# A change to a kernel

A Trainium2 kernel in raw Bass. Each change is traced through the code before it is run; then its result is given, and at the end why.

## The inputs

From the reference program:

~~~python
kernel_name = 'mk_macaron_d1_jaxref_r4_37a46c'
_drawn_inputs = setup_inputs
def setup_inputs(seed: int=0):
    np.random.seed(seed)
    _w = jnp.asarray
    def _L0_attn_setup():
        import jax, jax.numpy as jnp
        import numpy as np
        H = 16
        def _split_heads(t):
            B, N, D = t.shape
            return t.reshape(B, N, H, D // H).transpose(0, 2, 1, 3)
        key = jax.random.key(seed)
        ks = jax.random.split(key, 9)
        B, N, D = (4, 1024, 256)
        mk = lambda k, shape: jax.random.normal(k, shape, dtype=jnp.float32) * 0.02
        return {'x': jax.random.normal(ks[0], (B, N, D), dtype=jnp.float32), 'Wq': mk(ks[1], (D, D)), 'bq': mk(ks[2], (D,)), 'Wk': mk(ks[3], (D, D)), 'bk': mk(ks[4], (D,)), 'Wv': mk(ks[5], (D, D)), 'bv': mk(ks[6], (D,)), 'Wo': mk(ks[7], (D, D)), 'bo': mk(ks[8], (D,))}
    _L0_attn_in = _L0_attn_setup()
    def _L0_ffn_setup():
        import jax, jax.numpy as jnp
        import numpy as np
        E = 8
        K = 2
        CF = 1.25
        key = jax.random.key(seed)
        kx, kr, kg, ku, kd = jax.random.split(key, 5)
        D, F = (256, 1024)
        x = jax.random.normal(kx, (4, 512, D), dtype=jnp.float32)
        router_w = 0.02 * jax.random.normal(kr, (E, D), dtype=jnp.float32)
        wg = jax.random.normal(kg, (E, D, F), dtype=jnp.float32) / np.sqrt(D)
        wu = jax.random.normal(ku, (E, D, F), dtype=jnp.float32) / np.sqrt(D)
        wd = jax.random.normal(kd, (E, F, D), dtype=jnp.float32) / np.sqrt(F)
        return {'x': x, 'router_w': router_w, 'wg': wg, 'wu': wu, 'wd': wd}
    _L0_ffn_in = _L0_ffn_setup()
    _d = {'L0_attn_x': _L0_attn_in['x'], 'L0_attn_Wq': _L0_attn_in['Wq'], 'L0_attn_bq': _L0_attn_in['bq'], 'L0_attn_Wk': _L0_attn_in['Wk'], 'L0_attn_bk': _L0_attn_in['bk'], 'L0_attn_Wv': _L0_attn_in['Wv'], 'L0_attn_bv': _L0_attn_in['bv'], 'L0_attn_Wo': _L0_attn_in['Wo'], 'L0_attn_bo': _L0_attn_in['bo'], 'L0_ffn_router_w': _L0_ffn_in['router_w'], 'L0_ffn_wg': _L0_ffn_in['wg'], 'L0_ffn_wu': _L0_ffn_in['wu'], 'L0_ffn_wd': _L0_ffn_in['wd']}
    _x0 = _d['L0_attn_x']
    _d['L0_attn_x'] = jax.random.normal(jax.random.fold_in(jax.random.key(seed), 1), (4, 2048, 256), dtype=_x0.dtype)
    del _x0
    return _d
def setup_inputs(seed=0):
    import zlib
    import numpy as np
    out = dict(_drawn_inputs(seed))
    spreads = {}
    factors = {'L0_attn_Wq': 26.057,
     'L0_attn_bq': 200.0,
     'L0_attn_Wv': 8.0,
     'L0_attn_bv': 5.917,
     'L0_attn_Wo': 6.276}
    for name, (base, spread) in spreads.items():
        noise = np.random.default_rng([zlib.crc32(name.encode()), seed]).standard_normal(out[name].shape)
        drawn = base * np.exp(spread * noise) if base else spread * noise
        out[name] = jnp.asarray(drawn.astype(out[name].dtype))
    for name, factor in factors.items():
        out[name] = (out[name] * factor).astype(out[name].dtype)
    return out
~~~

## The kernel

This version passes the check below. Parts that the changes do not touch are left out, as marked.

~~~python
import concourse.bass as bass
from concourse import mybir
from contextlib import ExitStack
from collections import namedtuple
def macaron_block(nc, x, wq, bq, wv, bv, wo, bo, router_w, wg, wu, wd, out):
    f32, f16, b16, i32, u32 = (mybir.dt.float32, mybir.dt.float16, mybir.dt.bfloat16,
                               mybir.dt.int32, mybir.dt.uint32)
    ALU, ACT, AX = mybir.AluOpType, mybir.ActivationFunctionType, mybir.AxisListType
    add, sub, mult = ALU.add, ALU.subtract, ALU.mult
    P = 128
    B, SEQ, D = x.shape
    N = B * SEQ
    E, _, F = wg.shape
    C = int(1.25 * N / E)
    NT = N // P
    KD = D // P
    FT = F // P
    H = 16
    DH = D // H
    HS = float((DH ** 0.5) ** -0.25)
    QTOP = 2.0 ** 14
    BT = SEQ // P
    QUADS = BT // 4
    ST = C // P
    CH = 4
    CW = C // CH
    HB = 4
    UNITS = FT * CH
    G4 = 4
    PAIR = 2 * G4
    STEPS = NT // PAIR
    TC = NT // G4
    LT = 8
    LP = NT // LT
    EPS = 1e-5
    XSCALE = 2.0 ** 10
    WTOP = 13
    LOOP_STEPS = 56
    HSHIFT = 2.0 ** -39
    ROUNDS = 15
    ONE = 1 << 23
    xf = x.rearrange("b n d -> (b n) d")
    of = out.rearrange("b n d -> (b n) d")
    x_v = xf.rearrange("(t p) d -> p t d", p=P)
    o_v = of.rearrange("(t p) d -> p t d", p=P)
    ctx = ExitStack()
    with ctx:
        def sb(name, shape, dt):
            return ctx.enter_context(nc.sbuf_tensor(name, shape, dt))
        def sem(name):
            return ctx.enter_context(nc.semaphore(name))
        bank = [ctx.enter_context(nc.psum_tensor(f"bank{i}", [P, 512], f32)) for i in range(8)]
        rows_d = nc.dram_tensor("rows_d", [N, 2 * D], f16, kind="Internal").ap()
        x1_d = nc.dram_tensor("x1_d", [N, D], f32, kind="Internal").ap()
        rows_v = rows_d.rearrange("(t p) c -> p t c", p=P)
        x1_v = x1_d.rearrange("(t p) d -> p t d", p=P)
        xs = sb("xs", [P, NT, D], f32)
        flat = xs[:, :, :].rearrange("p t d -> p (t d)")
        hcols = FT * C
        hid = flat[:, 0:hcols].bitcast(f16).rearrange("p (a f c) -> p a f c", a=2, f=FT)
        stage = flat[:, hcols:hcols + ST * D].rearrange("p (s d) -> p s d", s=ST)
        rows = sb("rows", [P, 2, G4, 2 * D], f16)
# ... lines 63 to 69 stand in the diff
        ident = sb("ident", [P, P], f32)
        sel8 = sb("sel8", [P, E], f32)
        same_e = sb("same_e", [P, P], f32)
        before_e = sb("before_e", [P, P], f32)
        edesc = sb("edesc", [P, E], f32)
        mhalf = sb("mhalf", [P, G4], f32)
        slot_a = sb("slot_a", [P, P, LT], b16)
        slot_b = sb("slot_b", [P, ST], f32)
        digit_f = sb("digit_f", [P, ROUNDS + 1], f32)
        cand_f = sb("cand_f", [P, ROUNDS + 1, 4], f32)
        cand_i = sb("cand_i", [P, ROUNDS + 1, 4], i32)
        rw8 = sb("rw8", [E, D], f32)
        rwa = sb("rwa", [P, 2], f32)
        rws = sb("rws", [P, 8], f32)
        rwh = sb("rwh", [E, 2, D], f16)
        rwT = sb("rwT", [P, 2, KD, E], f16)
        lg = sb("lg", [P, NT, E], f32)
        t1 = sb("t1", [P, NT, E], f32)
        t2 = sb("t2", [P, NT, E], f32)
        t3 = sb("t3", [P, NT, E], f32)
        v1 = sb("v1", [P, NT], f32)
        v2 = sb("v2", [P, NT], f32)
        wT = sb("wT", [P, 4 * P], f32)
        kT = sb("kT", [P, 4 * P], f32)
        rT = sb("rT", [P, 4 * P], f32)
        cand = sb("cand", [P, 3, 4], i32)
        flags = sb("flags", [P, 3], f32)
        digit = sb("digit", [P, 1], f32)
        digit_at = sb("digit_at", [P, 1], i32)
        cnt = sb("cnt", [P, 3], f32)
        am4 = sb("am4", [P, 3, 4], f32)
        sc_all = sb("sc_all", [P, E, 6], f32)
        tot = sb("tot", [P, 4], f32)
        pos_a = sb("pos_a", [P, E, NT], b16)
        pos_b = sb("pos_b", [P, E, NT], b16)
        val = sb("val", [P, E, NT, 5], b16)
        hot_a = sb("hot_a", [P, 2, P, LT], b16)
        hot_b = sb("hot_b", [P, 2, LT, ST], b16)
        hot_v = sb("hot_v", [P, 2, LT, 5, ST], b16)
        id_next = sb("id_next", [P, ST], u32)
        id_cur = sb("id_cur", [P, ST], u32)
        w_next = sb("w_next", [P, ST], f32)
        w_tmp = sb("w_tmp", [P, ST], f32)
        w_fac = sb("w_fac", [P, ST], f32)
        lst = sb("lst", [P, 5 * ST], f32)
        v3 = sb("v3", [P, NT], f32)
        v4 = sb("v4", [P, NT], f32)
        raw_gu = sb("raw_gu", [P, 2, KD * F], f32)
        raw_d = sb("raw_d", [P, KD * F], f32)
        raw = [raw_gu[:, 0, :], raw_gu[:, 1, :], raw_d[:, :]]
        wgu = [sb(f"w16_{m}", [P, 2, KD, F], f16) for m in "gu"]
        wdn = sb("w16_d", [P, 2, FT, D], f16)
        am = sb("am", [P, 3], f32)
        am_top = sb("am_top", [3, 1], f32)
        sc_next = sb("sc_next", [P, 6], f32)
        sc_cur = sb("sc_cur", [P, 6], f32)
        gat = sb("gat", [P, ST, 2 * D], f16)
        xT = sb("xT", [P, 2 * KD, C], f16)
        unit_buf = sb("unit_buf", [P, G4 * 2 * D], f32)
        reached = xn[:, 0, 0:2, :].rearrange("p t d -> p (t d)")
        act_s = unit_buf[:, 0:2 * CW].rearrange("p (b c) -> p b c", b=2)
        h32 = unit_buf[:, 2 * CW:(2 + HB) * CW].rearrange("p (b c) -> p b c", b=HB)
        wq32 = sb("wq32", [P, KD, D], f32)
        wv32 = sb("wv32", [P, KD, D], f32)
        wo32 = sb("wo32", [P, KD, D], f32)
        wq16 = sb("wq16", [P, 2, KD, D], f16)
        bq32 = sb("bq32", [2, D], f32)
        bq_part = kT[0:2, KD * P:KD * P + D].bitcast(f16).rearrange("p (a d) -> p a d", a=2)
        bq16 = sb("bq16", [2, D], f16)
        bq_max = sb("bq_max", [2, 1], f32)
        bq_one = sb("bq_one", [2, P], f16)
        bo_b = sb("bo_b", [P, D], f32)
        bv_p = sb("bv_p", [P, KD], f32)
        same_h = sb("same_h", [P, P], f32)
        sel_h = sb("sel_h", [P, P // DH], f32)
        ones = sb("ones", [P, 1], f16)
        qb = gat[:, :, :].rearrange("p s c -> p (s c)")[:, 0:4 * G4 * D].bitcast(f32).rearrange(
            "p (b t d) -> p b t d", b=2, t=G4)
        ekb = xT[:, :, :].rearrange("p k c -> p (k c)")[:, 0:4 * G4 * D].bitcast(f32).rearrange(
            "p (b t d) -> p b t d", b=2, t=G4)
# ... lines 150 to 161 left out
        mx2 = sb("mx2", [P, 5], f32)
        m2_top_s = sb("m2_top_s", [1, 1], f32)
# ... lines 164 to 205 left out
        at_names = ("x1_in stat rstd xn hi lo q cent ex qs qhi qlo ekhi eklo gt gt_out "
                    "out x2 ctx ctm a m_amax m_max m_scale m_hi m_lo dstep").split()
        at = namedtuple("AttentionSems", at_names)(*(sem(f"at_{n}") for n in at_names))
# ... lines 209 to 215 left out
        def scales(ch, v, a, s, inv):
            ch.step(v.tensor_scalar_max(s, a, 2.0 ** -20))
            ch.step(v.tensor_scalar(s.bitcast(i32), s.bitcast(i32), 0x7F800000, None, ALU.bitwise_and))
            ch.step(v.tensor_scalar(s.bitcast(i32), s.bitcast(i32), -1.0, float((254 + WTOP) * ONE), mult, add))
            ch.step(v.tensor_scalar(inv.bitcast(i32), s.bitcast(i32), -1.0, float(254 * ONE), mult, add))
# ... lines 221 to 236 left out
        def bc(ap, axis, n):
# ... lines 238 to 240 left out
            return ap.to_broadcast(shape)
# ... lines 242 to 284 left out
        def _(pool):
            gs = Chain(pool, s_gstep)
            gs.mark(pool.memset(ident[:, :], 0.0))
            gs.step(pool.memset(ident16[:, :], 0.0))
            for m in (ident, ident16):
# ... lines 290 to 416 left out
        def _(sp):
            sp.dma_start(rw8[:, :], router_w).then_inc(s_rwld, 16)
            sp.dma_start(wq32[:, :, :], wq.rearrange("(k p) d -> p k d", p=P)).then_inc(s_rwld, 16)
            sp.dma_start(bq32[:, :], bq.unsqueeze(0).to_broadcast([2, D])).then_inc(s_rwld, 16)
# ... lines 421 to 469 left out
            for dst, src in ((wv32[:, :, :], wv.rearrange("(k p) d -> p k d", p=P)),
                             (wo32[:, :, :], wo.rearrange("(k p) d -> p k d", p=P)),
                             (bo_b[:, :], bo.unsqueeze(0).to_broadcast([P, D]))):
# ... lines 473 to 541 left out
        def _(act):
# ... lines 543 to 673 left out
            def m2_hi(m):
                act.wait_ge(at.m_scale, m + 1)
                act.activation(m2h[:, 0], m2f, ACT.Copy, scale=mx2[:, 2:3]).then_inc(at.m_hi, 1)
# ... lines 677 to 708 left out
        def _(dve):
            bs = Chain(dve, s_boot)
            dve.wait_ge(s_gstep, 4)
            bs.step(dve.tensor_reduce(sel8[:, :], ident[:, :].rearrange("p (t e) -> p e t", e=E), AX.X, add))
# ... lines 713 to 716 left out
            bx.mark(dve.tensor_reduce(rwa[:, 1:2], wq32[:, :, :].rearrange("p k d -> p (k d)"), AX.X, ALU.max,
                                      apply_absolute_value=True))
            bx.step(dve.tensor_reduce(bq_max[:, :], bq32[:, :], AX.X, ALU.max, apply_absolute_value=True))
            bx.step(dve.tensor_tensor(rwa[0:2, 1:2], rwa[0:2, 1:2], bq_max[:, :], ALU.max))
            bs.step(dve.tensor_reduce(rwa[0:E, 0:1], rw8[:, :], AX.X, ALU.max, apply_absolute_value=True))
            def router(n):
                if n == 0:
                    dve.wait_ge(s_bootpe, 1)
                    bs.step(dve.tensor_reduce(rw_top[:, :], bank[6][0:2, 0:P], AX.X, ALU.max))
                    dve.wait_ge(s_bootpe, 2)
                    scales(bx, dve, bank[6][:, P:P + 2], rws[:, 0:2], rws[:, 2:4])
# ... lines 728 to 735 left out
            def attention_constants():
# ... lines 737 to 739 left out
                bs.step(dve.tensor_scalar(bq_part[:, 1], bq_part[:, 1], ident[0:2, 1:2], None, mult))
                bs.mark(dve.scalar_tensor_tensor(bq16[:, :], bq_part[:, 0], ident[0:2, 0:1], bq_part[:, 1], mult, add))
                bs.mark(dve.memset(ones[:, :], 1.0))
                bs.mark(dve.memset(bq_one[:, :], XSCALE))
                bs.step(dve.tensor_reduce(sel_h[:, :], ident[:, :].rearrange("p (h d) -> p h d", d=DH), AX.X, add))
                bs.step(dve.tensor_copy(same_h[:, :].rearrange("p (h d) -> p h d", d=DH), bc(sel_h[:, :], 2, DH)))
            def weight_amax(S, m, n, i):
# ... lines 747 to 749 left out
                ch = dve.tensor_reduce(am4[:, m, i:i + 1], raw[m][:, i * q:(i + 1) * q], AX.X, ALU.max,
                                       apply_absolute_value=True)
                return ch
            def weight_top(S, n):
                dve.wait_ge(S.amax_all, 2 * n + 1)
                dve.tensor_reduce(am_top[:, :], bank[7][0:3, 0:P], AX.X, ALU.max).then_inc(S.amax_ready, 1)
            def weight_scales(S, ch, n):
# ... lines 757 to 759 left out
                else:
                    dve.wait_ge(S.amax_all, 2 * n + 2)
                    scales(ch, dve, bank[7][:, P:P + 3], sc_next[:, 0:3], sc_next[:, 3:6])
# ... lines 763 to 767 left out
            def ffn_in(S, ch, wait_x, head, beside):
                def stats(i, r):
# ... lines 770 to 775 left out
                    for g in range(G4):
                        ch.mark(dve.bn_aggr(mv[:, r, g, :], bst[:, r, g, :]))
                    ch.wait()
                    dve.tensor_scalar(rstd[:, r, :], mv[:, r, :, 1], EPS, XSCALE ** -2, add, mult).then_inc(S.stat_ready, 1)
                def norm(i, r):
# ... lines 781 to 783 left out
                    for g in range(G4):
                        last = dve.tensor_scalar(xn[:, r, g, :], tiles(xs, t + g, 1)[:, 0], mv[:, r, g, 0:1],
# ... lines 786 to 807 left out
            def route(S, ch):
                def top_two(h):
# ... lines 810 to 813 left out
                    ch.step(dve.tensor_reduce(m1, lgs, AX.X, ALU.max))
# ... lines 815 to 817 left out
                    ch.step(dve.tensor_reduce(m2, mask, AX.X, ALU.max))
# ... lines 819 to 821 left out
                    ch.step(dve.tensor_reduce(m1, ex, AX.X, add))
                    ch.mark(dve.tensor_reduce(m3, rest, AX.X, ALU.max))
# ... lines 824 to 829 left out
                    ch.mark(dve.tensor_reduce(m2, second, AX.X, ALU.max))
# ... lines 831 to 849 left out
                def rounds(i):
                    for k in range(3):
# ... lines 852 to 858 left out
                        if not S.scaled and not isinstance(i, int):
                            q = KD * F // 4
                            ch.mark(dve.tensor_reduce(am4[:, k, bass.ds(i, 1)], raw[k][:, bass.ds(i * q, q)], AX.X, ALU.max,
# ... lines 862 to 866 left out
                        ch.step(dve.scalar_tensor_tensor(cand[:, (k + 1) % 3, :], col(cand_i, r + 1)[:, 0], digit_at[:, :],
                                                         cand[:, k, 0:1].to_broadcast([P, 4]), ALU.bitwise_or,
# ... lines 869 to 875 left out
                if not S.scaled:
                    ch.wait()
                    dve.tensor_reduce(am[:, :], am4[:, :, :], AX.X, ALU.max).then_inc(S.amax_ready, 1)
# ... lines 879 to 930 left out
            def expert(S, ch, e, last):
# ... lines 932 to 960 left out
                if not last:
                    if not S.scaled:
                        ch.wait()
                        dve.tensor_reduce(am[:, :], am4[:, :, :], AX.X, ALU.max).then_inc(S.amax_ready, 1)
# ... lines 965 to 971 left out
                ffn_in(S, ch, wait_x, head, beside)
                route(S, ch)
                for i in range(LP):
                    list_piece(S, 0, i)
                list_read(S, ch, 0)
                for k in range(4):
                    dve.wait_ge(S.gu_hi, k + 1)
                    split_lo(k % 2, k // 2, S.gu_lo)
                with dve.Fori(0, E - 1) as e:
                    ch.enter(e, 3 + 1 + 3 + (0 if S.scaled else 12 + 4))
                    expert(S, ch, e, False)
                    ch.leave(E - 1)
                expert(S, ch, E - 1, True)
            ch = Chain(dve, at.dstep)
            def attention_start():
                attention_constants()
                dve.wait_ge(s_atw, 16 * 4)
                for k in range(KD):
                    ch.mark(dve.tensor_scalar(mbv[:, k, :], same_h[:, :], bv_p[:, k:k + 1], None, mult))
                dve.wait_ge(at.a, 1)
                ch.step(dve.tensor_scalar(bvo[:, :, :].rearrange("p k d -> p (k d)"), bank[7][:, :], HS, None, mult))
                ch.mark(dve.scalar_tensor_tensor(bvo[:, :, :], bc(bo_b[:, :], 1, KD), 1.0 / (H * HS), bvo[:, :, :], mult, add))
            def stats(b, j):
                q, r = QUADS * b + j, j % 2
                if isinstance(b, int) and b == 0:
                    dve.wait_ge(x1_first, 16 * min(j + 1, 3))
                elif isinstance(b, int) and b == 1:
                    dve.wait_ge(at.x1_in, 16 * (j + 1))
                elif j == 0:
                    dve.wait_ge(at.x1_in, 16 * 2 * QUADS)
                wait_for(dve, at.xn, q - 1)
                for g in range(G4):
                    ch.mark(dve.bn_stats(bst[:, r, g, :], tiles(xs, G4 * q + g, 1)[:, 0]))
                ch.wait()
                settle(dve)
                for g in range(G4):
                    ch.mark(dve.bn_aggr(mv[:, r, g, :], bst[:, r, g, :]))
                ch.wait()
                dve.tensor_scalar(nmean[:, r, :], mv[:, r, :, 0], -1.0, None, mult)
                dve.tensor_scalar(rstd[:, r, :], mv[:, r, :, 1], EPS, XSCALE ** -2, add, mult).then_inc(at.stat, 1)
            def finish(b, j):
                q = QUADS * b + j
                for k in range(2):
                    dve.wait_ge(at.out, 2 * q + k + 1)
                    settle(dve)
                    x_k = tiles(xs, G4 * q + 2 * k, 2)
                    dve.scalar_tensor_tensor(x_k, bank[6 + k][:, :].rearrange("p (t d) -> p t d", t=2), mx2[:, 4:5],
                                             x_k, mult, add).then_inc(at.x2, 1)
            def by_head(ap):
                return ap.rearrange("p (h d) -> p h d", d=DH)
            def heads_of(j):
                return qb[:, j % 2].rearrange("p t (h d) -> p (t h) d", d=DH)
            def center(b, j):
                q, q3 = QUADS * b + j, heads_of(j)
                part = [slice(k * 2 * H, (k + 1) * 2 * H) for k in range(2)]
                for k in range(2):
                    dve.wait_ge(at.q, 2 * q + k + 1)
                    ch.mark(dve.tensor_reduce(qmax[:, part[k]], by_head(bank[2 + k][:, :]), AX.X, ALU.max))
                ch.wait()
                wait_for(dve, at.qlo, q - 1)
                for k in range(2):
                    i = dve.tensor_tensor(q3[:, part[k]], by_head(bank[2 + k][:, :]), bc(qmax[:, part[k]], 2, DH), sub)
                i.then_inc(at.cent, 1)
            def sum_heads(b, j):
                dve.wait_ge(at.ex, QUADS * b + j + 1)
                ch.step(dve.tensor_reduce(qsum, heads_of(j), AX.X, add))
            def soften(b, j):
                q3 = heads_of(j)
                ch.step(dve.reciprocal(qsum, qsum))
                dve.scalar_tensor_tensor(q3, q3, HS * QTOP, bc(qsum, 2, DH), mult, mult).then_inc(at.qs, 1)
            def m2_ctx(m):
                dve.wait_ge(at.ctx, m + 1)
                dve.tensor_tensor(ctm, bank[6][:, 0:KD * P].rearrange("p (k d) -> p k d", k=KD),
                                  bc(same_h[:, :], 1, KD), mult).then_inc(at.ctm, 1)
            def m2_out(m):
                dve.wait_ge(at.a, m + 2)
                for k in range(KD):
                    ch.mark(dve.scalar_tensor_tensor(m2f[:, k, :], bank[7][:, k * D:(k + 1) * D], zr[:, k:k + 1],
                                                     bvo[:, k, :], mult, add))
                ch.wait()
                dve.tensor_reduce(mx2[:, 0:1], m2f, AX.XY, ALU.max, apply_absolute_value=True).then_inc(at.m_amax, 1)
            def m2_top(m):
                dve.wait_ge(at.m_max, 2 * m + 1)
                dve.tensor_reduce(m2_top_s[:, :], bank[1][0:1, 0:P], AX.X, ALU.max).then_inc(at.m_amax, 1)
            def m2_scale(m):
                dve.wait_ge(at.m_max, 2 * m + 2)
                scales(ch, dve, bank[1][:, P:P + 1], mx2[:, 2:3], mx2[:, 3:4])
                dve.tensor_scalar(mx2[:, 4:5], mx2[:, 3:4], 1.0 / QTOP, None, mult).then_inc(at.m_scale, 1)
            def m2_lo(m):
                dve.wait_ge(at.m_hi, m + 1)
                dve.scalar_tensor_tensor(m2h[:, 1], m2f, mx2[:, 2:3], m2h[:, 0], mult, sub).then_inc(at.m_lo, 1)
            def m2_sums(m):
                dve.wait_ge(at.gt, QUADS * (m + 1))
                ch.step(dve.reciprocal(zr[:, :], bank[5][:, 0:KD]))
                ch.mark(dve.tensor_scalar(zr[:, :], zr[:, :], HS, None, mult))
            def body(b, steps):
                for j in steps:
                    far, _, _, now, _, done = quads(b, j)
                    m = b - 1 if in_batches(b - 1) else None
                    if now:
                        center(*now)
                    if m is not None and j == 0:
                        m2_sums(m)
                        m2_ctx(m)
                        m2_out(m)
                    if far:
                        stats(*far)
                    if m is not None and j == 0:
                        m2_top(m)
                    if done and j == 1:
                        finish(done[0], 0)
                    if now:
                        sum_heads(*now)
                    if m is not None and j == 0:
                        m2_scale(m)
                    if now:
                        soften(*now)
                    if m is not None and j == 0:
                        m2_lo(m)
                    if done and j:
                        finish(*done)
            def looped(b, steps):
                if isinstance(b, int):
                    body(b, steps)
                else:
                    ch.enter(b - 1, LOOP_STEPS)
                    body(b, steps)
                    ch.leave(B - 2)
            def attention_end(n):
                if n == 1:
                    finish(B - 2, QUADS - 1)
                if n == 4:
                    m2_sums(B - 1)
                if n in (5, 7, 8, 9, 10):
                    {5: m2_ctx, 7: m2_out, 8: m2_top, 9: m2_scale, 10: m2_lo}[n](B - 1)
                if n >= 14 and n % 2 == 0:
                    finish(B - 1, n // 2 - 7)
            def x_loaded(i, r):
                first = isinstance(i, int) and i == 0
                dve.wait_ge(sems[0].loaded, 16 * (r + 1 if first else i + 2))
            ffn(sems[0], x_loaded, 1, router)
            attention_start()
            batches(dve, looped)
            dve.wait_ge(at.lo, B * QUADS)
            ffn(sems[1], lambda i, r: dve.wait_ge(at.x2, 4 * i + 4 + 2), 5, attention_end)
        @block.tensor
        def _(pe):
            pe.wait_ge(s_gstep, 4)
            pe.wait_ge(s_boot, 4)
            pe.transpose(bank[6][0:2, 0:P], rwa[:, :], ident[:, :]).then_inc(s_bootpe, 1)
            pe.wait_ge(s_boot, 5)
            pe.matmul(bank[6][:, P:P + 2], rw_top[:, :].to_broadcast([2, P]), ident[0:2, 0:2], start=True,
                      stop=True).then_inc(s_bootpe, 1)
            pe.wait_ge(s_boot, 7)
            for a in range(2):
                for k in range(KD):
                    o = (a * KD + k) * E
                    last = pe.transpose(bank16[7][:, o:o + E], rwh[:, a, k * P:(k + 1) * P], ident16[0:E, 0:E])
            last.then_inc(s_bootpe, 1)
            pe.wait_ge(s_boot, 8)
            HALVES = ((0, 0), (0, 1), (1, 0))
            def ffn_in(S, head, beside):
                def turn(q, r):
                    pe.wait_ge(S.lo_ready, q + 1 + 2)
                    for k in range(2):
                        pe.wait_ge(S.turned_ok, 2 * q + k + 1)
                        for t in range(2):
                            for c in range(2 * KD):
                                o = (t * 2 * KD + c) * P
                                i = pe.transpose(bank16[TURN_BANK[k]][:, o:o + P], rows[:, r, 2 * k + t, c * P:(c + 1) * P],
# ... lines 1142 to 1171 left out
            def weight_turn(S, n):
                pe.wait_ge(S.amax_ready, 2 * n + 1)
                pe.transpose(bank[7][0:3, 0:P], am[:, :], ident[:, :]).then_inc(S.amax_all, 1)
            def weight_spread(S, n):
                pe.wait_ge(S.amax_ready, 2 * n + 2)
                pe.matmul(bank[7][:, P:P + 3], am_top[:, :].to_broadcast([3, P]), ident[0:3, 0:3], start=True,
                          stop=True).then_inc(S.amax_all, 1)
            def route(S):
# ... lines 1180 to 1182 left out
                for g in range(G4):
                    last = pe.transpose(bank[3][:, g * P:(g + 1) * P], wT[:, g * P:(g + 1) * P], ident[:, :])
# ... lines 1185 to 1200 left out
                for g in range(G4):
                    last = pe.transpose(back[:, g], rT[:, g * P:(g + 1) * P], ident[:, :])
# ... lines 1203 to 1230 left out
                pe.wait_ge(S.d_lo, 2 * e + 2)
                for s in range(ST):
                    chunk = ((s + 1) * P - 1) // CW
                    pe.wait_ge(S.h_ready, UNITS * e + UNITS - CH + chunk + 1 + HB)
                    pe.wait_ge(S.d_out, ST * e + s + 1)
                    for f in range(FT):
                        for j, (a, w) in enumerate(HALVES):
                            mm = pe.matmul(bank[4 + s % 2][:, 0:D], hid[:, a, f, s * P:(s + 1) * P], wdn[:, w, f, :],
                                           start=(f == 0 and j == 0), stop=(f == FT - 1 and j == 2))
                    mm.then_inc(S.d_ready, 1)
                    if not last and not S.scaled and s == AMAX_TURN:
                        weight_turn(S, n)
                    if not last and not S.scaled and s == AMAX_SPREAD:
                        weight_spread(S, n)
            def ffn(S, head, beside):
                ffn_in(S, head, beside)
                route(S)
                for i in range(LP):
                    list_piece(S, 0, i)
                with pe.Fori(0, E - 1) as e:
                    expert(S, e, False)
                expert(S, E - 1, True)
            def attention_start():
                for k in range(KD):
                    if k == 0:
                        pe.wait_ge(at.dstep, KD)
                    i = pe.matmul(bank[7][:, k * D:(k + 1) * D], mbv[:, k, :], wo32[:, k, :], start=True, stop=True)
                i.then_inc(at.a, 1)
            def queries(b, j, k):
                q = QUADS * b + j
                wait_for(pe, at.cent, q)
                if k == 0:
                    pe.wait_ge(xt_in[j % 2], turned_by((b, j)))
                for t in range(2):
                    for n, (a, w) in enumerate(HALVES):
                        for d in range(KD):
                            i = pe.matmul(bank[2 + k][:, t * D:(t + 1) * D], at_xt[j % 2][:, 2 * k + t, a * KD + d, :],
                                          wq16[:, w, d, :], start=(n == 0 and d == 0), stop=False)
                    i = pe.matmul(bank[2 + k][:, t * D:(t + 1) * D], bq_one[:, :], bq16[:, :], start=False, stop=True)
                i.then_inc(at.q, 1)
            def keys(b, j):
                pe.wait_ge(at.eklo, QUADS * b + j + 1)
                for t in range(G4):
                    for m in range(KD):
                        for n, (a, w) in enumerate(HALVES):
                            pe.matmul(bank[4][:, m * D:(m + 1) * D], at_rows[j][:, t, a * D + m * P:a * D + (m + 1) * P],
                                      ekrow[:, j % 2, t, w * D:(w + 1) * D], start=(j == t == m == n == 0),
                                      stop=(j == QUADS - 1 and t == G4 - 1 and m == KD - 1 and n == 2))
                        for a in range(2):
                            i = pe.matmul(bank[5][:, m:m + 1], ekrow[:, j % 2, t, a * D + m * P:a * D + (m + 1) * P],
                                          ones[:, :], start=(j == t == m == a == 0),
                                          stop=(j == QUADS - 1 and t == G4 - 1 and m == KD - 1 and a == 1))
                i.then_inc(at.gt, 1)
            def finish(b, j):
                q = QUADS * b + j
                if j == 0:
                    pe.wait_ge(at.m_lo, b + 1)
                pe.wait_ge(qt_in[j % 2], turned_by((b, j)))
                for k in range(2):
                    if j:
                        pe.wait_ge(at.x2, 2 * q + k - 1 + 2)
                    for t in range(2):
                        for n, (a, w) in enumerate(HALVES):
                            for d in range(KD):
                                i = pe.matmul(bank[6 + k][:, t * D:(t + 1) * D], qT[:, G4 * j + 2 * k + t, a * KD + d, :],
                                              m2h[:, w, d, :], start=(n == 0 and d == 0), stop=(n == 2 and d == KD - 1))
                    i.then_inc(at.out, 1)
            def m2_ctx(m):
                pe.wait_ge(at.gt_out, m + 1)
                pe.wait_ge(at.x2, 2 * QUADS * m - 1 + 2)
                for n in range(KD):
                    for k in range(KD):
                        i = pe.matmul(bank[6][:, n * P:(n + 1) * P], wv32[:, k, n * P:(n + 1) * P],
                                      gt_s[:, k, n * P:(n + 1) * P], start=(k == 0), stop=(k == KD - 1))
                i.then_inc(at.ctx, 1)
            def m2_out(m):
                pe.wait_ge(at.ctm, m + 1)
                pe.wait_ge(at.x2, 2 * QUADS * m + 2)
                for k in range(KD):
                    i = pe.matmul(bank[7][:, k * D:(k + 1) * D], ctm[:, k, :], wo32[:, k, :], start=True, stop=True)
                i.then_inc(at.a, 1)
            def m2_turn(m):
                pe.wait_ge(at.m_amax, 2 * m + 1)
                pe.transpose(bank[1][0:1, 0:P], mx2[:, 0:1], ident[:, :]).then_inc(at.m_max, 1)
            def m2_spread(m):
                pe.wait_ge(at.m_amax, 2 * m + 2)
                pe.matmul(bank[1][:, P:P + 1], m2_top_s[:, :].to_broadcast([1, P]), ident[0:1, 0:1], start=True,
                          stop=True).then_inc(at.m_max, 1)
            def body(b, steps):
                for j in steps:
                    _, _, turned, _, past, done = quads(b, j)
                    if j == 0 and in_batches(b - 1):
                        m2_out(b - 1)
                    if done and j:
                        finish(done[0], j if j > 1 else 0)
                    if turned:
                        queries(*turned, 0)
                    if j == 0 and in_batches(b - 1):
                        m2_turn(b - 1)
                    if turned:
                        queries(*turned, 1)
                    if j == 0 and in_batches(b - 1):
                        m2_spread(b - 1)
                    if done and j == 1:
                        finish(*done)
                    if past:
                        keys(*past)
                    if j == QUADS - 1 and in_batches(b):
                        m2_ctx(b)
            def attention_end(n):
                if n == -1:
                    finish(B - 2, QUADS - 1)
                    keys(B - 1, QUADS - 1)
                if n == 0:
                    m2_ctx(B - 1)
                if n == 1:
                    m2_out(B - 1)
                if n == 2:
                    m2_turn(B - 1)
                if n == 3:
                    m2_spread(B - 1)
                if n >= 4:
                    finish(B - 1, n - 4)
            ffn(sems[0], 0, nothing)
            attention_start()
            batches(pe, body)
            pe.wait_ge(at.cent, B * QUADS)
            attention_end(-1)
            ffn(sems[1], 3, attention_end)
_INS = ['L0_attn_x', 'L0_attn_Wq', 'L0_attn_bq', 'L0_attn_Wv', 'L0_attn_bv', 'L0_attn_Wo', 'L0_attn_bo',
        'L0_ffn_router_w', 'L0_ffn_wg', 'L0_ffn_wu', 'L0_ffn_wd']
def kernel(**inputs):
    import numpy as _np
    import concourse.bacc as _bacc
    from concourse import mybir as _mybir
    from concourse.bass_utils import run_bass_kernel_spmd as _run
    nc = _bacc.Bacc("TRN2", target_bir_lowering=False, num_devices=1)
    arrays, args = {}, []
    for name in _INS:
        a = _np.ascontiguousarray(inputs[name])
        arrays[f"in_{name}"] = a
        args.append(nc.dram_tensor(f"in_{name}", a.shape, _mybir.dt.from_np(a.dtype), kind="ExternalInput").ap())
    x = arrays["in_L0_attn_x"]
    out = nc.dram_tensor("out_x", x.shape, _mybir.dt.from_np(x.dtype), kind="ExternalOutput").ap()
    macaron_block(nc, *args, out)
    r = _run(nc, [arrays], core_ids=[0])
    return r.results[0]["out_x"]
~~~

## The check

Each version is built for the chip and then run in the instruction-level simulator with its race detector on. The run must end, and the outputs must be finite and agree with the reference within bounds. A version can fail by a data race, a semaphore race, a deadlock, NaN or inf, wrong values, a read of memory that it has not written, or a refusal by the build. The simulator fills memory that was never written with NaN and refuses most reads of bytes that still belong to an earlier tile. The race detector takes semaphore waits and drains, with what follows from them, as order. Queue order serves between TensorE's matmuls and transposes, except in the row-tile case below; on another engine it does not order a compute instruction's write after an earlier compute instruction's read, whatever the distance. It also counts as data races, when nothing orders them, two engines on one PSUM bank and 32-partition quadrant, reads included; two matmuls from different row tiles of one tiling mode into one bank and quadrant; and two Pool instructions in which different Q7 cores both read or both write the same 16 partitions, the cores being counted from each operand's start partition. A wait on an engine's compute instruction covers its earlier compute instructions. Most reads of SBUF or PSUM bytes last written under another tensor's name are refused, padding included.

## Change 1, to the kernel above

~~~diff
--- before.py
+++ after.py
@@ -63,7 +63,7 @@
         xn = sb("xn", [P, 2, G4, D], f32)
         xt2 = sb("xt2", [P, 2, 2, 2 * KD, P], f16)
         bst = sb("bst", [P, 2, G4, 6], f32)
-        mv = sb("mv", [P, 2, G4, 2], f32)
+        mv = bank[1][:, 256:256 + 4 * G4].rearrange("p (r g s) -> p r g s", r=2, g=G4)
         rstd = sb("rstd", [P, 2, G4], f32)
         nmean = sb("nmean", [P, 2, G4], f32)
         ident16 = sb("ident16", [P, P], f16)
~~~

### Trace

1. The diff has one hunk. `mv`, the [P, 2, G4, 2] f32 tile of mean and variance, stops being its own SBUF tensor and becomes a view of `bank[1]`, columns 256 to 271 (4*G4 = 16 words, bytes 1024 to 1087 of the 2 KiB bank), on all 128 partitions. Writers and readers of `mv` in `stats` and `norm` now reach PSUM bank 1. No semaphore, wait or count changes.

2. Is the view well formed? `bank` is built before line 63, so the name exists. 2*4*2 = 16 matches the 16 columns, and `mv[:, r, g, :]` is two f32 words. No build fault appears here.

3. Are the operands legal? The `bn_aggr` output is f32, so it meets the 4-byte rule for a VectorE write to PSUM. Its input `bst` stays in SBUF. `mv[:, r, :, 0]` and `mv[:, r, :, 1]` are single PSUM tensor inputs on VectorE. In `norm`, `mv[:, r, g, 0:1]` is a pointer scalar, which does not count against the one-tensor limit in PSUM. No printed access to `mv` is by Pool or DMA. Legality raises no fault.

4. Are the bytes written before being read? In `stats`, four `bn_aggr` fill columns `r*8 + 2g` and the next, then `ch.wait()`, then the reads. On VectorE itself the chain wait orders write and read. The remaining matter is who else uses bank 1.

5. The printed users of bank 1 are: `pe.transpose(bank[1][0:1, 0:P], mx2[:, 0:1], ...)` in `m2_turn`, `pe.matmul(bank[1][:, P:P + 1], ...)` in `m2_spread`, and VectorE's reads in `m2_top` and `m2_scale`. Columns used are 0 to 128, so bytes do not overlap with 256 to 271. Bytes are not the whole test: the Trainium skill's PSUM page states that two engines on one bank and 32-partition quadrant collide even at disjoint columns. `m2_turn` writes partition 0, quadrant 0; `m2_spread` writes all four quadrants; `bn_aggr` writes all four.

6. Does anything order `m2_turn` against the `bn_aggr` writes? VectorE's `body` at j = 0 with m = b-1 runs `center`, `m2_sums`, `m2_ctx`, `m2_out`, `stats(*far)`, `m2_top`. `m2_out(m)` ends with `.then_inc(at.m_amax, 1)`, raising it to 2m+1. PE's `m2_turn` waits only `pe.wait_ge(at.m_amax, 2 * m + 1)`. For m = 0 that is 1: once reached, PE may transpose into bank 1 while VectorE goes on into `stats`.

7. Could `far` be empty at j = 0, leaving no `stats` there? `quads` is not printed, but the step count settles it for the looped body. Per j, `center` marks 2, `sum_heads` 1, `soften` 1: 16 over four j. The j = 0 work adds `m2_sums` 2, `m2_out` 2, `m2_scale` 4: 8. `stats` marks 4 + 4 = 8. `LOOP_STEPS = 56` leaves 32 = 4 * 8, so `stats` runs at every j, j = 0 included. `ch.leave(B - 2)` gives two trips.

8. Do the waits inside `stats` close it? They are `at.x1_in`, a DMA arrival, `wait_for(dve, at.xn, q - 1)`, an earlier tile's normalisation, and `ch.wait()` on VectorE's own chain. None is an increment by `m2_turn(m)`. The first VectorE wait on that transpose is `at.m_max, 2 * m + 1` in `m2_top`, after `stats`. In the other direction, PE's wait precedes the `bn_aggr` instructions, so it does not cover them. `queries(*turned, 0)` precedes `m2_turn` on PE, but its `wait_for(pe, at.cent, q)` refers to `center` work, issued before `stats` in this body. Writes to bank 1 by both engines are left unordered.

9. The other pair: `m2_spread` waits `at.m_amax >= 2m+2`, given by `m2_top` after `stats`, which covers the earlier `bn_aggr` and reads. The next `stats`, at j = 1, follows `m2_scale`, which waits `at.m_max >= 2m+2`. That pair is ordered.

10. Remaining places: `TURN_BANK` is in left-out lines. A turn writes t, c up to 8*128 two-byte columns, a whole 2 KiB bank, so bank 1 there would add conflicts or overwritten statistics. The printed lines do not say, so nothing rests on it.

11. Ranking: the unordered pair of steps 6 to 8 exists on every schedule, since no semaphore chain joins the transpose to `bn_aggr`. Disjoint columns keep values intact along that pair, so wrong numbers come second. The forecast is a reported PSUM bank conflict between TensorE and VectorE on bank 1.

Verdict before the run: it fails with a data race (chance of passing: 4 in 100).

### Result

The version failed with a data race.

~~~text
PsumBankConflict: PSUM bank conflict (core 0): DVE WRITE(bank1) and the earlier PE WRITE(bank1) both use PSUM bank 1, partitions 0-31, and nothing orders them: the earlier instruction is PE instruction #6543 and engine DVE is only synchronized with PE instructions through #6528.
Prior Instruction I-9309 :  PE Matmult wait:S[at_m_amax]>=R[PE_tmp_9306] out=[dt.float32@bank1_set:[[512, 1], [1, 128]]] in=[dt.float32@ident_set:[[128, 128], [1, 128]], dt.float32@mx2_set:[[5, 128], [1, 1]]] start_tensor_calc=True stop_tensor_calc=True is_transpose=True tile_size=(128, 32) tile_position=(0, 0)  update:S[at_m_max]++1
Current Instruction I-4967 : DVE BNStatsAggregate out=[dt.float32@bank1_set+256:[[512, 128], [1, 2]]] in=[dt.float32@bst_set:[[48, 128], [1, 6]]]  update:S[at_dstep]++1
~~~

## Trying a fix

Steps 5 to 8 found it: PE #6543 is the `m2_turn` transpose behind `at_m_amax`, I-4967 the `bn_aggr` in `stats`. A repair must part both `m2` writes from `mv`, in `attention_end` too. Bank 7 is free once `m2_out` has been read.

~~~diff
--- before.py
+++ after.py
@@ -1053,8 +1053,8 @@
             def m2_top(m):
                 dve.wait_ge(at.m_max, 2 * m + 1)
-                dve.tensor_reduce(m2_top_s[:, :], bank[1][0:1, 0:P], AX.X, ALU.max).then_inc(at.m_amax, 1)
+                dve.tensor_reduce(m2_top_s[:, :], bank[7][0:1, 0:P], AX.X, ALU.max).then_inc(at.m_amax, 1)
             def m2_scale(m):
                 dve.wait_ge(at.m_max, 2 * m + 2)
-                scales(ch, dve, bank[1][:, P:P + 1], mx2[:, 2:3], mx2[:, 3:4])
+                scales(ch, dve, bank[7][:, P:P + 1], mx2[:, 2:3], mx2[:, 3:4])
                 dve.tensor_scalar(mx2[:, 4:5], mx2[:, 3:4], 1.0 / QTOP, None, mult).then_inc(at.m_scale, 1)
             def m2_lo(m):
@@ -1312,8 +1312,8 @@
             def m2_turn(m):
                 pe.wait_ge(at.m_amax, 2 * m + 1)
-                pe.transpose(bank[1][0:1, 0:P], mx2[:, 0:1], ident[:, :]).then_inc(at.m_max, 1)
+                pe.transpose(bank[7][0:1, 0:P], mx2[:, 0:1], ident[:, :]).then_inc(at.m_max, 1)
             def m2_spread(m):
                 pe.wait_ge(at.m_amax, 2 * m + 2)
-                pe.matmul(bank[1][:, P:P + 1], m2_top_s[:, :].to_broadcast([1, P]), ident[0:1, 0:1], start=True,
+                pe.matmul(bank[7][:, P:P + 1], m2_top_s[:, :].to_broadcast([1, P]), ident[0:1, 0:1], start=True,
                           stop=True).then_inc(at.m_max, 1)
             def body(b, steps):
~~~

The `m2` scratch now lies in bank 7. `at.m_amax` covers VectorE's reads of `m2_out` there, and `finish` waits `at.m_lo`, after `m2_scale` has read it. Counts and space stay the same, and no accumulation group is open there. `mv` keeps bank 1. The risk is a conflict with a left-out user of bank 1 or 7, likely absent since the first feed-forward part and earlier attention statistics ran clean. Chance of passing: 85 in 100.

The patched version passed the check.

The pass confirms that bank 7 can hold the `m2` scratch beside `mv` in bank 1. It is a cure, though not run on a chip: the two engines no longer share a bank there, no wait is added and `mv` stays in PSUM. The printed `m2` steps already ran in sequence, so no printed overlap is given up. The forecast guessed at left-out lines, and its "ran clean" goes beyond the message. The `attention_end` pairs were not tested alone. The words "must part both" say too much: the check asks only for order, which step 9 finds for `m2_spread` in `body`, so a wait that orders `m2_turn` against `bn_aggr` would serve for the reported pair.

## Why change 1 failed

The deciding rule is the check's, and the Trainium skill's PSUM page gives it too: accesses by two engines to one bank and 32-partition quadrant must be ordered, even at disjoint columns. Before the change `mv` was an SBUF tensor, so `bn_aggr` did not touch PSUM. By that page a chip would be harmed whenever the accesses overlap: `PSUM_COLLISION`, with VectorE's write mostly dropped.

The trace in hindsight. Step 11 is too broad where it says that disjoint columns keep values intact: by the Trainium skill's PSUM page, on a chip a colliding VectorE write is mostly dropped even at disjoint columns. Step 8's list of the waits in `stats` is incomplete: it leaves out `x1_first`, used only for batch 0, and the call `settle(dve)`, whose definition is not printed; the message shows that the pair stays unordered all the same. Steps 6 and 8 decided it. Step 7's sum, 16 + 8 + 32 = 56, matches `LOOP_STEPS`, but it infers the unprinted `quads` from that constant and takes `scales` at its four printed steps. Step 10 left open whether `TURN_BANK` uses bank 1. The patched version keeps `mv` there and passes, so the check finds no conflict from it. Step 9's ordered pair also stands for `body`; it does not treat `attention_end`. The trace did not follow the `stats` and `norm` of `ffn_in`, which use `mv` too; the pass shows no conflict from them once the `m2` steps have left bank 1, and does not say whether they also met `m2_turn` or `m2_spread` in the failing version.

To carry over. When a VectorE scratch tile moves into unused columns of a PSUM bank, list every access by TensorE or ScalarE to that bank and quadrant, reads included, and check that each is ordered against every new access, because disjoint columns do not separate engines.
